# A change to a kernel

A Trainium2 kernel in raw Bass. Each change is traced through the code before it is run; then its result is given, and at the end why.

## The inputs

From the reference program:

~~~python
kernel_name = 'mk_flamingo_gated_d1_seqx_r8_3ce19a'
~~~

The reference program's inputs, by name, type and shape:

~~~text
x: float32 [64, 64, 128]
ctx_1024: float32 [64, 64, 128]
mask_Bx1xS2_if1: int32 [64, 1, 64]
g_xattn: float32 [1]
g_ffn: float32 [1]
L0_xattn_Wq: float32 [128, 128]
L0_xattn_bq: float32 [128]
L0_xattn_Wk: float32 [128, 128]
L0_xattn_bk: float32 [128]
L0_xattn_Wv: float32 [128, 128]
L0_xattn_bv: float32 [128]
L0_xattn_Wo: float32 [128, 128]
L0_xattn_bo: float32 [128]
L0_ffn_W1: float32 [8, 128, 512]
L0_ffn_b1: float32 [8, 512]
L0_ffn_W2: float32 [8, 512, 128]
L0_ffn_b2: float32 [8, 128]
L0_ffn_Wr: float32 [128, 8]
L0_ffn_br: float32 [8]
~~~

## The kernel

This version passes the check below. Parts that the changes do not touch are left out, as marked.

~~~python
import math
from contextlib import ExitStack
import numpy as np
import concourse.bass as bass
from concourse import mybir
F32 = mybir.dt.float32
F16 = mybir.dt.float16
I32 = mybir.dt.int32
ALU = mybir.AluOpType
ACT = mybir.ActivationFunctionType
AX = mybir.AxisListType
PE_ENGINE, SP_ENGINE = mybir.EngineType.PE, mybir.EngineType.SP
P = 128
B, S, D = 64, 64, 128
H, HD = 16, 8
T = B * S // P
NE, FF = 8, 512
FC = FF // P
NS = T + NE - 1
NA = 4
STK = 32
ROW_MASK = 25
MASKED = -60000.0
SCALE = 1.0 / math.sqrt(HD)
EPS = 1e-5
OUT_OF_RANGE = 8192
RING = 4
GOT = 6
W_SCALE = 64.0
QX = D + NE
ROW = 144
R_LOGIT, R_MEAN, R_VAR, R_STD, R_GATE, R_ID = 128, 136, 137, 138, 139, 140
CAP = 33 * P
SORTED = NE * CAP + P
GRP = 4
CHUNKS = ((0, 4), (4, 8), (8, 16), (16, 24), (24, 32))
GROUPS = ((0, 8), (8, 16), (16, 24), (24, 30), (30, 32))
LAST_LAG = 9
C_ID, C_COS, C_SIN, C_IOTA, C_REV, C_POW, C_EPS, NCF = 0, 128, 136, 144, 184, 192, 193, 194
K_ID, K_TRI, K_ONE, K_EXP, K_SEL, K_BASE, NCH = 0, 128, 256, 384, 1408, 2432, 2440
def constants():
    f = np.zeros((P, NCF), np.float32)
    h = np.zeros((P, NCH), np.float16)
    r = np.arange(P)
    f[:, C_ID:C_ID + P] = np.eye(P)
    half = HD // 2
    div = np.exp(np.arange(half, dtype=np.float32) * np.float32(-(math.log(10000.0) / half)))
    ang = (np.arange(S, dtype=np.float32)[:, None] * div[None, :]).astype(np.float32)
    cos, sin = np.cos(ang.astype(np.float64)), np.sin(ang.astype(np.float64))
    c = np.repeat(cos, 2, axis=1)
    s = np.stack([-sin, sin], axis=-1).reshape(S, HD)
    f[:, C_COS:C_COS + HD] = np.tile(c, (P // S, 1))
    f[:, C_SIN:C_SIN + HD] = np.tile(s, (P // S, 1))
    f[:, C_IOTA:C_IOTA + NS] = np.arange(NS)[None, :]
    f[:, C_REV:C_REV + NE] = NE - np.arange(NE)[None, :]
    f[:, C_POW] = -0.5
    f[:, C_EPS] = EPS
    h[:, K_ID:K_ID + P] = np.eye(P)
    h[:, K_TRI:K_TRI + P] = r[:, None] < r[None, :]
    h[:, K_ONE:K_ONE + P] = 1
    e = h[:, K_EXP:K_EXP + NE * P].reshape(P, NE, P)
    for i in range(NE):
        e[i, i, :] = 1
        e[32 + i, i, :] = 1
    sel = h[:, K_SEL:K_SEL + 8 * P].reshape(P, 8, P)
    for j in range(8):
        for hh in range(2):
            sel[2 * j + hh, j, S * hh:S * hh + S] = -1
    h[:, K_BASE:K_BASE + NE] = (CAP // P) * np.arange(NE)[None, :]
    ids = (P * np.arange(T)[None, :] + r[:, None]).astype(np.int32)
    return f, h, ids
def wait(eng, sem, n):
    if n > 0:
        eng.wait_ge(sem, n)
def alone(eng, passed):
    eng.sem_inc(passed, 1)
def build(nc, x, ctx_t, mask, g_x, g_f, Wq, bq, Wk, bk, Wv, bv, Wo, bo, W1, b1, W2, b2, Wr, br,
          x_t, WoN, const_f, const_h, const_i, rows, out):
    stack = ExitStack()
    with stack:
        def sb(name, shape, dt=F32):
            return stack.enter_context(nc.sbuf_tensor(name, shape, dt))
        def sem(name):
            return stack.enter_context(nc.semaphore(name))
        cf = sb("cf", [P, NCF])
# ... lines 86 to 123 left out
        br_bc = sb("br_bc", [P, NE])
# ... lines 125 to 132 left out
        x_all = sb("x_all", [P, T, ROW])
# ... lines 134 to 143 left out
        WIN = 2 * H * STK + 8
# ... lines 145 to 157 left out
        rvar2 = sb("rvar2", [P, T, 1])
        logit = sb("logit", [P, T, NE])
        lmax = sb("lmax", [P, T])
        ldif = sb("ldif", [P, T, NE])
        lexp = sb("lexp", [P, T, NE])
        lsum = sb("lsum", [P, T])
        gate = sb("gate", [P, T])
        eq = sb("eq", [P, T, NE])
        cand = sb("cand", [P, T, NE])
        cmax = sb("cmax", [P, T])
        oh = sb("oh", [P, T, NE], F16)
        ohsum = sb("ohsum", [P, len(GROUPS) + 1, NE], F16)
        ohpart = sb("ohpart", [P, len(GROUPS), NE])
        place = sb("place", [P, T, NE])
        dest = sb("dest", [P, T])
# ... lines 173 to 193 left out
        ps = [stack.enter_context(nc.psum_tensor(f"ps{i}", [P, 1024], F32)) for i in range(4)]
# ... lines 195 to 209 left out
        s_wq, s_wkv, s_wr, s_const, s_cf, s_mk, s_qb, s_kb, s_vo, s_late, s_bld, s_ids = (sem(n) for n in (
            "wq_loaded", "wkv_loaded", "wr_loaded", "const16_loaded", "const32_loaded", "mask_loaded", "query_bias_loaded",
            "key_bias_loaded", "output_weights_loaded", "late_weights_loaded", "expert_biases_loaded", "ids_loaded"))
        s_x = [sem(f"x_loaded{c}") for c in range(len(CHUNKS))]
        s_xt = [sem(f"x_transposed_loaded{c}") for c in range(len(CHUNKS))]
        s_ct = [sem(f"context_loaded{c}") for c in range(len(CHUNKS))]
        s_w1ld = [sem(f"w1_loaded{i}") for i in range(2)]
        s_w2ld, s_w1hi, s_w1lo = sem("w2_loaded"), sem("w1_hi_made"), sem("w1_lo_made")
        (s_avg, s_kz, s_z0, s_z1, s_bq, s_mn, s_mb, s_means, s_wc, s_ks, s_tg, s_prep, s_woT, s_c, s_cs, s_bh, s_idc,
         s_blank, s_warm, s_oh0, s_wow) = (sem(n) for n in (
             "averager_made", "kbd_zeroed", "biases_zeroed", "stacks_zeroed", "key_bias_split", "mask_steps", "mask_made",
             "means_made", "weights_centred", "key_weights_scaled", "gates_ready", "setup_steps", "output_weights_scaled",
             "output_bias_made", "output_bias_split", "expert_biases_split", "ids_copied", "blank_rows_made",
             "gelu_table_loaded", "count_base_ready", "output_router_scaled"))
        s_vz, s_v1, s_kz2, s_cz = sem("value_buffers_zeroed"), sem("value_ones_made"), sem("kbd_second_half_zeroed"), sem("output_bias_zeroed")
        s_wox, s_const2, s_idw, s_zb = sem("output_router_made"), sem("selectors_loaded"), sem("identity_copied"), sem("expert_biases_zeroed")
        kbd_ld = [sem(f"kbd_loaded{i}") for i in range(RING)]
        (bn_s, bn_a, rv1, rs1, qkv_done, qe_ev, lx_ev, k_ev, v_ev, rope1, rope2, rope_done, hi_done, lo_done, mrow,
         stk_done, kT_ev, qT_ev, s_done, mx_done, mxT_done, mxT_ev, st_done, p_rdy, pv_done, o_ev, oT_done, rden_done,
         on_done, onT_done, onT_ev, op_done, x2_done, bn2_s, bn2_a) = (sem(n) for n in (
             "stats", "mean_var", "var_eps", "rstd_made", "projected", "q_scaled", "router_part_copied", "k_copied", "v_copied",
             "rope_cos", "rope_sin", "rope_made", "hi_made", "lo_made", "mask_row_made", "stacks_transposed",
             "kT_copied", "qT_copied", "scores_made", "max_made", "max_transposed", "max_copied", "scoresT_made",
             "probs_made", "pv_made", "o_copied", "o_transposed", "rden_made", "o_normalised", "on_transposed", "on_copied",
             "attn_projected", "x2_made", "stats2", "mean_var2"))
        (g_var, g_std, g_step, g_dif, g_exp, g_oh, g_sum, g_rank, g_dest, g_gate, g_end, g_endi, g_off, g_te, g_read) = (
            sem(n) for n in (
                "route_var_eps", "route_rstd", "route_step", "route_differences", "route_exp", "route_onehot",
                "route_counted", "route_ranks", "route_places", "route_gates", "route_ends", "route_ends_copied",
                "tile_offsets", "tile_experts", "route_ranks_read"))
        g_sent, g_fill = sem("rows_scattered"), sem("blank_rows_stored")
        sp_passed, pool_passed, act_passed = sem("sp_passed"), sem("pool_passed"), sem("act_passed")
        f_z, f_T, f_hi, f_lo, f_h, f_gelu, f_y, f_fin = (sem(n) for n in (
            "ffn_normalised", "ffn_transposed", "ffn_hi", "ffn_lo", "ffn_hidden", "ffn_gelu", "ffn_y", "ffn_final"))
        f_got = [sem(f"ffn_loaded{i}") for i in range(GOT)]
        f_st = [sem(f"ffn_scattered{i}") for i in range(RING)]
        ct_d = ctx_t.rearrange("d (t n) -> d t n", n=P)
        xt_d = x_t.rearrange("d (t n) -> d t n", n=P)
        x_d = x.rearrange("b s d -> (b s) d").rearrange("(t p) d -> p t d", p=P)
        out_d = out.rearrange("b s d -> (b s) d")
        vec = lambda a: a.rearrange("(o n) -> o n", o=1)
        def chunk_of(t):
            return next(c for c, (a, b) in enumerate(CHUNKS) if a <= t < b)
        def heads(a, first, n):
            return a[:, first:first + n * STK].rearrange("p (h r) -> p h r", r=STK)
        def q_stack(par):
            return heads(stk[:, par, :], 0, H)
        def k_stack(par):
            return heads(stk[:, par, :], H * STK + 8, H)
        def over_h(a, n):
            return a.rearrange("p (o d) -> p o d", o=1).broadcast_to([P, n, HD])
        def pipeline(step):
            for i in range(T + LAST_LAG):
                step(i)
        def live(t):
            return 0 <= t < T
        GROUP_AT = {b - 1 + 6: g for g, (a, b) in enumerate(GROUPS)}
        STATS_AT = {i: (4 + 2 * i, 5 + 2 * i) if i < 4 else (i + 8,) for i in range(T - 8)}
        RSTD_AT = {1: 1, 3: 2, 7: 3, 11: 4, 15: 5, 19: 6, 23: 7}
        SCATTER_AT = {**{i: 1 for i in range(16, 32)}, 32: 3, 33: 3, 34: 2}
        EXPERT_AT = {4 + 3 * e: e for e in range(NE)}
        block = stack.enter_context(nc.Block())
        @block.sync
        def _(sp):
            sp.dma_start(wq_t[:, :], Wq).then_inc(s_wq, 16)
            sp.dma_start(wr_n[:, :], Wr).then_inc(s_wr, 16)
            a, b = CHUNKS[0]
            sp.dma_start(x_all[:, a:b, 0:D], x_d[:, a:b, :]).then_inc(s_x[0], 16)
            sp.dma_start(wk_t[:, :], Wk).then_inc(s_wkv, 16)
            sp.dma_start(mask_i[:, :], mask).then_inc(s_mk, 16)
# ... lines 280 to 284 left out
            a, b = CHUNKS[1]
            sp.dma_start(x_all[:, a:b, 0:D], x_d[:, a:b, :]).then_inc(s_x[1], 16)
            sp.dma_start(wo_t[:, :], Wo).then_inc(s_vo, 16)
            sp.dma_start(wo_n[:, :], WoN).then_inc(s_vo, 16)
# ... lines 289 to 291 left out
            sp.dma_start(gates[:, 1:2], vec(g_f).partition_broadcast(P)).then_inc(s_late, 16)
            sp.dma_start(br_bc[:, :], vec(br).partition_broadcast(P)).then_inc(s_late, 16)
            a, b = CHUNKS[2]
            sp.dma_start(x_all[:, a:b, 0:D], x_d[:, a:b, :]).then_inc(s_x[2], 16)
            def rows_of(c):
                a, b = CHUNKS[c]
                sp.dma_start(x_all[:, a:b, 0:D], x_d[:, a:b, :]).then_inc(s_x[c], 16)
            def columns_of(c):
                a, b = CHUNKS[c]
                sp.dma_start(xt_all[:, a:b, :], xt_d[:, a:b, :]).then_inc(s_xt[c], 16)
            def context_of(c):
                a, b = CHUNKS[c]
                sp.dma_start(ct_all[:, a:b, :], ct_d[:, a:b, :]).then_inc(s_ct[c], 16)
            def step(i):
                t = i - 1
                if live(t):
                    s, par = t % RING, t % 2
                    sp.wait_ge(kT_ev, t + 1)
                    alone(sp, sp_passed)
                    if t < RING:
                        sp.wait_ge(s_kz if t < 2 else s_kz2, 1)
                        alone(sp, sp_passed)
                    wait(sp, st_done, t - RING + 1)
                    alone(sp, sp_passed)
                    for g in range(4):
                        r = slice(STK * g, STK * g + STK)
                        sp.dma_start(kbd[r, s, g // 2, :, g % 2, :],
                                     kT[r, par, :, :].rearrange("p a (b k) -> p (a b) k", b=2)).then_inc(kbd_ld[s], 16)
                if i in (3, 9, 15):
                    columns_of(2 + (i - 3) // 6)
                if i in (5, 11, 17):
                    context_of(2 + (i - 5) // 6)
                if i in (6, 12):
                    rows_of(3 + (i - 6) // 6)
                if i == 2:
                    sp.dma_start(ids[:, :], const_i).then_inc(s_ids, 16)
                if i == 14:
                    sp.wait_ge(s_zb, 2)
                    alone(sp, sp_passed)
                    for r in (0, 32):
                        sp.dma_start(b1_f[r:r + NE, :], b1).then_inc(s_bld, 16)
                        sp.dma_start(b2_f[r:r + NE, :], b2).then_inc(s_bld, 16)
                if i in EXPERT_AT:
                    e = EXPERT_AT[i]
                    wait(sp, s_w1lo, e - 1)
                    alone(sp, sp_passed)
                    sp.dma_start(w1_f[:, e % 2, :], W1[e, :, :]).then_inc(s_w1ld[e % 2], 16)
                    sp.dma_start(w2_f[:, e, :, :], W2[e, :, :].rearrange("(c p) d -> p c d", p=P)).then_inc(s_w2ld, 16)
# ... lines 340 to 369 left out
        def _(pool):
# ... lines 371 to 374 left out
            def rstd_of(c):
                ts = slice(c * GRP, (c + 1) * GRP)
                pool.wait_ge(rv1, c + 1)
                pool.tensor_tensor(rstd[:, ts, :], rvar[:, ts, :],
                                   cf[:, C_POW:C_POW + 1].rearrange("p (o n) -> p o n", o=1).broadcast_to([P, GRP, 1]),
                                   ALU.pow).then_inc(rs1, 1)
            def rstd2_of(g):
                a, b = GROUPS[g]
                pool.wait_ge(g_var, g + 1)
                pool.tensor_tensor(x_all[:, a:b, R_STD:R_STD + 1], rvar2[:, a:b, :],
                                   cf[:, C_POW:C_POW + 1].rearrange("p (o n) -> p o n", o=1).broadcast_to([P, b - a, 1]),
                                   ALU.pow).then_inc(g_std, 1)
            rstd_of(0)
            sent = [0]
            def scatter():
                t = sent[0]
                g = next(n for n, (a, b) in enumerate(GROUPS) if a <= t < b)
                pool.wait_ge(g_dest, g + 1)
                pool.wait_ge(g_gate, g + 1)
                alone(pool, pool_passed)
                pool.indirect_dma_start(
                    out=rows, out_offset=bass.IndirectOffsetOnAxis(ap=dest_i[:, t:t + 1], axis=0),
                    in_=x_all[:, t, :], in_offset=None,
                    bounds_check=SORTED - 1, oob_is_err=False).then_inc(g_sent, 16)
                sent[0] += 1
            def step(i):
                t = i - 1
                if live(t):
                    par = t % 2
                    pool.wait_ge(hi_done, 2 * t + 2)
                    wait(pool, stk_done, t - 1)
                    f = rot[:, par, :].rearrange("p (h d) -> p h d", d=HD)
                    win = heads(stk[:, par, :], 0, 2 * H)
                    pool.tensor_tensor(win[:, :, 16:24], f, win[:, :, 8:16], ALU.subtract).then_inc(lo_done, 1)
                for _ in range(SCATTER_AT.get(i, 0)):
                    scatter()
                t = i
                if live(t):
                    par = t % 2
                    pool.wait_ge(qe_ev, t + 1)
                    pool.wait_ge(k_ev, t + 1)
                    wait(pool, hi_done, 2 * t - 2)
                    wait(pool, lo_done, t - 1)
                    f = qk[:, par, :].rearrange("p (h d) -> p h d", d=HD)
                    swapped = qk[:, par, :].rearrange("p (c two) -> p c two", two=2)[:, :, ::-1]
                    sin_p = sin_t.rearrange("p (o c two) -> p o c two", o=1, two=2).broadcast_to([P, 2 * H, HD // 2, 2])
                    pool.tensor_tensor(rot[:, par, :].rearrange("p (h d) -> p h d", d=HD), f, over_h(cos_t, 2 * H),
                                       ALU.mult).then_inc(rope1, 1)
                    pool.tensor_tensor(rot_s[:, par, :].rearrange("p (h c two) -> p h c two", c=HD // 2, two=2),
                                       qk[:, par, :].rearrange("p (h c two) -> p h c two", c=HD // 2, two=2)[:, :, :, ::-1],
                                       sin_p, ALU.mult).then_inc(rope2, 1)
                    pool.wait_ge(rope2, t + 1)
                    pool.tensor_tensor(rot[:, par, :], rot[:, par, :], rot_s[:, par, :], ALU.add).then_inc(rope_done, 1)
                if i in RSTD_AT:
                    rstd_of(RSTD_AT[i])
                if i == 4:
                    pool.memset(blank[:, :], 0.0).then_inc(s_blank, 1)
                    pool.wait_ge(s_blank, 1)
                    pool.memset(blank_i[:, R_ID:R_ID + 1], OUT_OF_RANGE).then_inc(s_blank, 1)
                    pool.memset(x_all[:, :, R_ID:ROW], 0.0).then_inc(s_idc, 1)
                if i in GROUP_AT:
                    rstd2_of(GROUP_AT[i])
# ... lines 437 to 450 left out
        def _(act):
# ... lines 452 to 454 left out
            act.dma_start(wkv[:, D:2 * D], Wv).then_inc(s_wkv, 16)
            act.dma_start(cf[:, :], const_f).then_inc(s_cf, 16)
            act.dma_start(ch[:, 0:K_EXP + P], const_h[:, 0:K_EXP + P]).then_inc(s_const, 16)
            a, b = CHUNKS[1]
# ... lines 459 to 462 left out
            def step(i):
# ... lines 464 to 475 left out
                if live(t):
                    par, s = t % 2, t % RING
                    act.wait_ge(qe_ev, t + 1)
                    act.activation(x_all[:, t, R_LOGIT:R_LOGIT + NE], ps_lx, ACT.Copy).then_inc(lx_ev, 1)
                    if t == 0:
                        act.wait_ge(s_mb, 2)
# ... lines 482 to 522 left out
                if i - 2 in GROUP_AT:
                    g = GROUP_AT[i - 2]
                    a, b = GROUPS[g]
                    act.wait_ge(g_dif, g + 1)
                    act.activation(lexp[:, a:b, :], ldif[:, a:b, :], ACT.Exp).then_inc(g_exp, 1)
            pipeline(step)
            act.activation(warm[:, :], gates[:, :], ACT.Gelu).then_inc(s_warm, 1)
            def ffn(i):
                t = i
                if t < NS:
                    act.wait_ge(f_T, t + 1)
                    wait(act, f_h, t - 1)
                    act.activation(gT[:, t % 2, 0, :], bank[t % 2][:, 0:P], ACT.Copy).then_inc(f_hi, 1)
                t = i - 1
                if 0 <= t < NS:
                    act.wait_ge(f_h, t + 1)
                    wait(act, f_y, t - 1)
                    act.activation(hT[:, t % 2, :, :].rearrange("p c n -> p (c n)"), bank[2 + t % 2], ACT.Gelu,
                                   scale=1.0 / W_SCALE).then_inc(f_gelu, 1)
# ... lines 542 to 544 left out
        def _(pe):
            pe.wait_ge(s_wq, 16)
            pe.wait_ge(s_wr, 16)
            pe.wait_ge(s_avg, 1)
            pe.matmul(bank[0][:, 0:D], avg[:, :], wq_t[:, :], start=True, stop=True)
            pe.matmul(bank[0][:, D:QX], avg[:, :], wr_n[:, :], start=True, stop=True).then_inc(s_means, 1)
            def rank_of(g):
                a, b = GROUPS[g]
                n = b - a
                pe.wait_ge(g_oh, g + 1)
                pe.wait_ge(g_sum, g + 1)
                pe.wait_ge(x2_done, min(T, b + 2))
                o = ps_rank[:, 0:n * NE].rearrange("p (t e) -> p t e", e=NE)
                pe.matmul(o, tri_h, oh[:, a:b, :], start=True, stop=False)
                for m in range(n - 1):
                    k = n - 1 - m
                    pe.matmul(o[:, m + 1:n, :], ones_h,
                              oh[:, a + m:a + m + 1, :].broadcast_to([P, k, NE]), start=False, stop=False)
                mm = pe.matmul(o, ones_h, ohsum[:, g:g + 1, :].broadcast_to([P, n, NE]), start=False, stop=True)
                if g == len(GROUPS) - 1:
                    mm = pe.matmul(ps_end, ones_h, ohsum[:, g + 1, :], start=True, stop=True)
                mm.then_inc(g_rank, 1)
            def step(i):
# ... lines 568 to 602 left out
                    pe.wait_ge(v_ev, t * 4 + 4)
                    wait(pe, on_done, t)
                    for b in range(2):
                        for j in range(8):
                            r = 32 * (j % 4)
                            c = (j // 4) * P + b * S
                            mm = pe.matmul(ps_o[r:r + 32, c:c + S], vx[:, s, b, j, :], pr[:, par, j, b, :],
                                           start=True, stop=True)
                    mm.then_inc(pv_done, 1)
                if i - 2 in GROUP_AT:
                    rank_of(GROUP_AT[i - 2])
                t = i - 5
                if live(t):
                    if t == 0:
                        pe.wait_ge(s_cs, 2)
                    pe.wait_ge(on_done, t + 1)
                    wait(pe, x2_done, t)
                    if i - 2 in GROUP_AT:
                        pe.wait_ge(g_read, GROUP_AT[i - 2] + 1)
                    pe.transpose(ps_onT, on[:, t % 2, :], ident).then_inc(onT_done, 1)
                t = i - 2
                if live(t):
                    s = t % RING
                    pe.wait_ge(kbd_ld[s], (t // RING) * 64 + 64)
                    pe.wait_ge(qT_ev, t + 1)
                    wait(pe, mx_done, t)
                    for a in range(NA):
                        for b in range(2):
# ... lines 631 to 664 left out
                if live(t):
                    pe.wait_ge(mx_done, t + 1)
                    pe.wait_ge(qT_ev, min(T, t + 2))
                    wait(pe, mxT_ev, t)
                    pe.transpose(ps_mx, mx[:, t % 2, :], ident_h).then_inc(mxT_done, 1)
# ... lines 670 to 680 left out
            def ffn(i):
                if i % 8 == 0 and i < NS:
                    n = min(8, NS - i)
                    regs = nc.values_load_multi_w_load_instructions(
                        te_i[0:1, i:i + n], engines=[PE_ENGINE], min_val=0, max_val=NE - 1,
                        skip_runtime_bounds_check_because="the number of an expert is a sum of seven comparisons, so 0 to 7")[1]
                    experts.update({i + m: r for m, r in enumerate(regs)})
                t = i
                if t < NS:
                    pe.wait_ge(f_z, t + 1)
                    wait(pe, f_lo, t - 1)
                    pe.transpose(bank[t % 2][:, 0:P], z[:, t % 2, :], ident).then_inc(f_T, 1)
                t = i - 1
                if 0 <= t < NS:
                    e, par = experts[t], t % 2
                    pe.wait_ge(f_lo, t + 1)
                    wait(pe, f_gelu, t - 1)
                    for c in range(FC):
                        o = bank[2 + par][:, P * c:P * c + P]
                        w_h = w1_h[:, bass.ds(e, 1), P * c:P * c + P].rearrange("p o n -> p (o n)")
                        w_l = w1_l[:, bass.ds(e, 1), P * c:P * c + P].rearrange("p o n -> p (o n)")
                        one = exp_h[:, bass.ds(e, 1), :].rearrange("p o n -> p (o n)")
                        pe.matmul(o, b1_h[:, P * c:P * c + P], one, start=True, stop=False)
                        pe.matmul(o, w_h, gT[:, par, 0, :], start=False, stop=False)
                        pe.matmul(o, w_h, gT[:, par, 1, :], start=False, stop=False)
                        mm = pe.matmul(o, w_l, gT[:, par, 0, :], start=False, stop=True)
                    mm.then_inc(f_h, 1)
                t = i - 2
                if 0 <= t < NS:
                    e, par = experts.pop(t), t % 2
                    pe.wait_ge(f_gelu, t + 1)
                    wait(pe, f_fin, t - 1)
                    o = bank[4 + par][:, 0:D]
                    one = exp_h[:, bass.ds(e, 1), :].rearrange("p o n -> p (o n)")
                    pe.matmul(o, one, b2_h[:, :], start=True, stop=False)
                    for c in range(FC):
                        mm = pe.matmul(o, hT[:, par, c, :], w2_f[:, bass.ds(e, 1), c, :].rearrange("p o n -> p (o n)"),
                                       start=False, stop=(c == FC - 1))
                    mm.then_inc(f_y, 1)
# ... lines 720 to 722 left out
        def _(dve):
# ... lines 724 to 732 left out
            def stats_of(t):
                if t == CHUNKS[chunk_of(t)][0]:
                    dve.wait_ge(s_x[chunk_of(t)], 16)
                dve.bn_stats(st6[:, t % 2, :], x_all[:, t, 0:D]).then_inc(bn_s, 1)
                dve.wait_ge(bn_s, t + 1)
                dve.bn_aggr(mv[:, t, :], st6[:, t % 2, :]).then_inc(bn_a, 1)
                if t % GRP == GRP - 1:
                    dve.wait_ge(bn_a, t + 1)
                    ts = slice(t + 1 - GRP, t + 1)
                    dve.tensor_scalar(rvar[:, ts, :], mv[:, ts, 1:2], EPS, None, ALU.add).then_inc(rv1, 1)
            for t in range(GRP):
                stats_of(t)
# ... lines 745 to 752 left out
            up, low = slice(0, 64), slice(32, 64)
            dve.tensor_scalar(bk_h[up, :], bk_f[up, :], W_SCALE, None, ALU.mult).then_inc(s_bq, 1)
            dve.wait_ge(s_bq, 1)
            dve.scalar_tensor_tensor(out=bk_h[low, :], in0=bk_f[low, :], scalar=W_SCALE, in1=bk_h[low, :],
                                     op0=ALU.mult, op1=ALU.subtract).then_inc(s_bq, 1)
            dve.wait_ge(s_mk, 16)
            dve.tensor_copy(mask_f[:, :], mask_i[:, :]).then_inc(s_mn, 1)
            dve.wait_ge(s_mn, 1)
            dve.tensor_scalar(mask_f[:, :], mask_f[:, :], 0.0, None, ALU.not_equal).then_inc(s_mn, 1)
            dve.wait_ge(s_mn, 2)
            dve.tensor_scalar(mask_b[:, :], mask_f[:, :], 1.0, -MASKED, ALU.subtract, ALU.mult).then_inc(s_mb, 1)
            dve.tensor_scalar(mask_s[:, :], mask_f[:, :], 1.0 / W_SCALE, None, ALU.mult).then_inc(s_mb, 1)
            def output_bias():
                dve.wait_ge(s_cf, 16)
                dve.wait_ge(s_vo, 64)
                dve.tensor_copy(id_wr[:, 0:P], ident).then_inc(s_idw, 1)
                dve.tensor_tensor(c_tmp[:, :], wo_n[:, :], bv_bc[:, :], ALU.mult).then_inc(s_prep, 1)
                dve.wait_ge(s_prep, 1)
                dve.tensor_reduce(c_col[:, 0:1], c_tmp[:, :], AX.X, ALU.add).then_inc(s_prep, 1)
                dve.wait_ge(s_prep, 2)
                dve.tensor_scalar(c_col[:, 1:2], c_col[:, 0:1], bo_col[:, :], None, ALU.add).then_inc(s_prep, 1)
                dve.wait_ge(s_prep, 3)
                dve.wait_ge(s_tg, 1)
                dve.tensor_scalar(c_col[:, 2:3], c_col[:, 1:2], tg[:, 0:1], None, ALU.mult).then_inc(s_prep, 1)
                dve.wait_ge(s_prep, 4)
                dve.tensor_scalar(c_bc[:, :], ones_h, c_col[:, 2:3], None, ALU.mult).then_inc(s_prep, 1)
                dve.tensor_scalar(wo_x[:, 0:D], wo_t[:, :], tg[:, 0:1], None, ALU.mult).then_inc(s_wow, 1)
                dve.wait_ge(s_wox, 1)
                dve.tensor_scalar(wo_x[:, D:QX], bank[4][:, 0:NE], tg[:, 0:1], None, ALU.mult).then_inc(s_wow, 1)
            def output_bias_halves():
                dve.wait_ge(s_c, 1)
                dve.wait_ge(s_cz, 1)
                dve.tensor_copy(c_h[up, :], bank[4][up, P:P + QX]).then_inc(s_cs, 1)
                dve.wait_ge(s_cs, 1)
                dve.tensor_tensor(c_h[low, :], bank[4][low, P:P + QX], c_h[low, :], ALU.subtract).then_inc(s_cs, 1)
            def expert_biases():
                dve.wait_ge(s_bld, 64)
                dve.tensor_scalar(b1_h[:, :], b1_f[:, :], W_SCALE, None, ALU.mult).then_inc(s_bh, 1)
                dve.tensor_copy(b2_h[:, :], b2_f[:, :]).then_inc(s_bh, 1)
                dve.wait_ge(s_bh, 2)
                lo = slice(32, 32 + NE)
                dve.scalar_tensor_tensor(out=b1_h[lo, :], in0=b1_f[lo, :], scalar=W_SCALE, in1=b1_h[lo, :],
                                         op0=ALU.mult, op1=ALU.subtract).then_inc(s_bh, 1)
                dve.tensor_tensor(b2_h[lo, :], b2_f[lo, :], b2_h[lo, :], ALU.subtract).then_inc(s_bh, 1)
            steps = [0]
            def then(ins):
                steps[0] += 1
                ins.then_inc(g_step, 1)
                dve.wait_ge(g_step, steps[0])
            def over_e(a, n):
                return a.rearrange("p (t o) -> p t o", o=1).broadcast_to([P, n, NE])
            def over_t(a, n):
                return a.rearrange("p (o e) -> p o e", o=1).broadcast_to([P, n, NE])
            def route_var(g):
                a, b = GROUPS[g]
                dve.wait_ge(bn2_a, b)
                dve.tensor_scalar(rvar2[:, a:b, :], x_all[:, a:b, R_VAR:R_VAR + 1], EPS, None, ALU.add).then_inc(g_var, 1)
            def route_onehot(g):
                a, b = GROUPS[g]
                n = b - a
                ts = slice(a, b)
                if g == 0:
                    dve.wait_ge(s_late, 48)
                    dve.wait_ge(s_cf, 16)
                dve.wait_ge(g_std, g + 1)
                then(dve.tensor_tensor(logit[:, ts, :], x_all[:, ts, R_LOGIT:R_LOGIT + NE],
                                       x_all[:, ts, R_STD:R_STD + 1].broadcast_to([P, n, NE]), ALU.mult))
                then(dve.tensor_tensor(logit[:, ts, :], logit[:, ts, :], over_t(br_bc[:, :], n), ALU.add))
                then(dve.tensor_reduce(lmax[:, ts], logit[:, ts, :], AX.X, ALU.max))
                dve.tensor_tensor(ldif[:, ts, :], logit[:, ts, :], over_e(lmax[:, ts], n), ALU.subtract).then_inc(g_dif, 1)
                then(dve.tensor_tensor(eq[:, ts, :], logit[:, ts, :], over_e(lmax[:, ts], n), ALU.is_equal))
                then(dve.tensor_tensor(cand[:, ts, :], eq[:, ts, :], over_t(cf[:, C_REV:C_REV + NE], n), ALU.mult))
                then(dve.tensor_reduce(cmax[:, ts], cand[:, ts, :], AX.X, ALU.max))
                dve.tensor_tensor(oh[:, ts, :], cand[:, ts, :], over_e(cmax[:, ts], n), ALU.is_equal).then_inc(g_oh, 1)
                dve.wait_ge(g_oh, g + 1)
                then(dve.tensor_reduce(ohpart[:, g, :], oh[:, ts, :].rearrange("p t e -> p e t"), AX.X, ALU.add))
                dve.tensor_tensor(ohsum[:, g + 1, :], ohsum[:, g, :], ohpart[:, g, :], ALU.add).then_inc(g_sum, 1)
            def route_places(g):
                a, b = GROUPS[g]
                n = b - a
                ts = slice(a, b)
                dve.wait_ge(g_rank, g + 1)
                dve.tensor_tensor(place[:, ts, :], ps_rank[:, 0:n * NE].rearrange("p (t e) -> p t e", e=NE),
                                  oh[:, ts, :], ALU.mult).then_inc(g_read, 1)
                dve.wait_ge(g_read, g + 1)
                then(dve.tensor_reduce(dest[:, ts], place[:, ts, :], AX.X, ALU.add))
                dve.tensor_copy(dest_i[:, ts], dest[:, ts]).then_inc(g_dest, 1)
                if g == len(GROUPS) - 1:
                    dve.tensor_copy(end_i[:, :], ps_end).then_inc(g_endi, 1)
                    then(dve.tensor_copy(end_f[:, :], ps_end))
            def route_gates(g):
                a, b = GROUPS[g]
                ts = slice(a, b)
                dve.wait_ge(g_exp, g + 1)
                then(dve.tensor_reduce(lsum[:, ts], lexp[:, ts, :], AX.X, ALU.add))
                then(dve.reciprocal(gate[:, ts], lsum[:, ts]))
                dve.tensor_scalar(x_all[:, ts, R_GATE], gate[:, ts], tg[:, 1:2], None, ALU.mult).then_inc(g_gate, 1)
            def tile_tables():
                then(dve.scalar_tensor_tensor(out=n_f[:, :], in0=base_h, scalar=-float(P), in1=end_f[:, :],
                                              op0=ALU.mult, op1=ALU.add))
                then(dve.tensor_scalar(n_f[:, :], n_f[:, :], float(P - 1), None, ALU.add))
                then(dve.tensor_copy(n_i[:, 0, :], n_f[:, :]))
                then(dve.tensor_scalar(n_i[:, 1, :], n_i[:, 0, :], 7, None, ALU.arith_shift_right))
                then(dve.tensor_copy(base[:, 0, 5:4 + NE], n_i[:, 1, 0:NE - 1]))
                then(dve.tensor_scalar(jump[:, 0:NE - 1], base[:, 0, 5:4 + NE], -float(P), float(CAP), ALU.mult, ALU.add))
                for n in range(3):
                    d = 1 << n
                    p, q = base[:, n % 2, :], base[:, 1 - n % 2, :]
                    then(dve.tensor_tensor(q[:, 4:4 + NE], p[:, 4:4 + NE], p[:, 4 - d:4 - d + NE], ALU.add))
                def og(a):
                    return a.rearrange("p (o n) -> p o n", o=1).broadcast_to([1, NS, NE - 1])
                then(dve.tensor_tensor(te_c[:, :, :],
                                       cf[0:1, C_IOTA:C_IOTA + NS].rearrange("p (n o) -> p n o", o=1).broadcast_to([1, NS, NE - 1]),
                                       og(base[0:1, 1, 5:4 + NE]), ALU.is_ge))
                then(dve.tensor_tensor(off_c[:, :, :], te_c[:, :, :], og(jump[0:1, 0:NE - 1]), ALU.mult))
                then(dve.tensor_reduce(off_f[:, 0, :], off_c[:, :, :], AX.X, ALU.add))
                then(dve.scalar_tensor_tensor(out=off_f[:, 1, :], in0=cf[0:1, C_IOTA:C_IOTA + NS], scalar=float(P),
                                              in1=off_f[:, 0, :], op0=ALU.mult, op1=ALU.add))
                then(dve.tensor_scalar(off_f[:, 2, :], off_f[:, 1, :], end_f[0:1, NE - 1:NE], None, ALU.min))
                dve.tensor_copy(off_i[:, :], off_f[:, 2, :]).then_inc(g_off, 1)
                then(dve.tensor_reduce(te_f[:, :], te_c[:, :, :], AX.X, ALU.add))
                dve.tensor_copy(te_i[:, :], te_f[:, :]).then_inc(g_te, 1)
            def step(i):
                t = i - 5
                if live(t):
                    dve.wait_ge(oT_done, t + 1)
                    wait(dve, on_done, t - 1)
                    o_ps = ps_oT.rearrange("p (h c) -> p h c", c=16)
                    dve.reciprocal(rden[:, t % 2, :], o_ps[:, :, HD]).then_inc(rden_done, 1)
                    dve.wait_ge(rden_done, t + 1)
                    wait(dve, onT_done, t - 1)
                    dve.tensor_tensor(on[:, t % 2, :].rearrange("p (h d) -> p h d", d=HD), o_ps[:, :, 0:HD],
                                      rden[:, t % 2, :].rearrange("p (h o) -> p h o", o=1).broadcast_to([P, H, HD]),
                                      ALU.mult).then_inc(on_done, 1)
                if i - 3 in EXPERT_AT:
                    e = EXPERT_AT[i - 3]
                    dve.wait_ge(s_w1hi, e + 1)
                    dve.scalar_tensor_tensor(out=w1_l[:, e, :], in0=w1_f[:, e % 2, :], scalar=W_SCALE,
                                             in1=w1_h[:, e, :], op0=ALU.mult, op1=ALU.subtract).then_inc(s_w1lo, 1)
                t = i
                if live(t):
                    if t == 0:
                        dve.wait_ge(s_qb, 16)
                    dve.wait_ge(rs1, t // GRP + 1)
                    dve.wait_ge(qkv_done, t + 1)
                    wait(dve, rope2, t - 1)
                    dve.scalar_tensor_tensor(out=qk[:, t % 2, 0:D], in0=ps_q, scalar=rstd[:, t, :], in1=bq_bc[:, :],
                                             op0=ALU.mult, op1=ALU.add).then_inc(qe_ev, 1)
                t = i - 6
                if live(t):
                    dve.wait_ge(op_done, t + 1)
                    dve.wait_ge(lx_ev, t + 1)
                    dve.tensor_tensor(x_all[:, t, 0:QX], ps_op, x_all[:, t, 0:QX], ALU.add).then_inc(x2_done, 1)
                if i - 2 in GROUP_AT:
                    route_places(GROUP_AT[i - 2])
                t = i - 1
                if live(t):
                    dve.wait_ge(stk_done, t + 1)
                    if t >= 2:
                        dve.wait_ge(kbd_ld[(t - 2) % RING], ((t - 2) // RING + 1) * 64)
                    dve.tensor_copy(kT[:, t % 2, :, :].rearrange("p a n -> p (a n)"), ps_stk[:, NA * P:2 * NA * P]
                                    ).then_inc(kT_ev, 1)
                for t in STATS_AT.get(i, ()):
                    stats_of(t)
                t = i - 2
                if live(t):
                    dve.wait_ge(s_done, t + 1)
                    wait(dve, mxT_done, t - 1)
                    dve.tensor_reduce(mx[:, t % 2, 0:H], ps_s[:, :].rearrange("p (h k) -> p h k", k=S), AX.X, ALU.max
                                      ).then_inc(mx_done, 1)
                t = i
                if live(t):
                    par = t % 2
                    dve.wait_ge(rope_done, t + 1)
                    wait(dve, stk_done, t - 1)
                    win = heads(stk[:, par, :], 0, 2 * H)
                    f = rot[:, par, :].rearrange("p (h d) -> p h d", d=HD)
                    q_f, k_f = (f[:, w * H:w * H + H, :].rearrange("p h (o d) -> p h o d", o=1).broadcast_to([P, H, 2, HD])
                                for w in range(2))
                    dve.tensor_copy(win[:, 0:H, 0:16].rearrange("p h (c d) -> p h c d", c=2), q_f).then_inc(hi_done, 1)
# ... lines 933 to 935 left out
                if live(t):
                    dve.wait_ge(x2_done, t + 1)
                    dve.bn_stats(st6b[:, t % 2, :], x_all[:, t, 0:D]).then_inc(bn2_s, 1)
                    dve.wait_ge(bn2_s, t + 1)
                    dve.bn_aggr(x_all[:, t, R_MEAN:R_MEAN + 2], st6b[:, t % 2, :]).then_inc(bn2_a, 1)
                if i == 3:
                    dve.memset(c_h[:, :], 0.0).then_inc(s_cz, 1)
# ... lines 943 to 949 left out
                if i == 8:
                    dve.wait_ge(s_ids, 16)
                    dve.wait_ge(s_idc, 1)
                    dve.tensor_copy(x_int[:, :, R_ID], ids[:, :]).then_inc(s_idc, 1)
                    dve.wait_ge(s_const2, 16)
                    dve.tensor_copy(ohsum[:, 0, :], base_h).then_inc(s_oh0, 1)
                    dve.memset(base[:, :, :], 0.0).then_inc(s_oh0, 1)
                if i in GROUP_AT:
                    route_var(GROUP_AT[i])
                if i - 1 in GROUP_AT:
                    route_onehot(GROUP_AT[i - 1])
                if i - 2 in GROUP_AT:
                    route_gates(GROUP_AT[i - 2])
            pipeline(step)
            tile_tables()
            def ffn(i):
                t = i
                if t < NS:
                    s = t % GOT
                    dve.wait_ge(f_got[s], 16 * (t // GOT + 1))
                    wait(dve, f_T, t - 1)
                    dve.tensor_scalar(z[:, t % 2, :], got[:, s, 0:D], got[:, s, R_MEAN:R_MEAN + 1],
                                      got[:, s, R_STD:R_STD + 1], ALU.subtract, ALU.mult).then_inc(f_z, 1)
                t = i - 1
                if 0 <= t < NS:
                    dve.wait_ge(f_hi, t + 1)
                    wait(dve, f_h, t - 1)
                    dve.tensor_tensor(gT[:, t % 2, 1, :], bank[t % 2][:, 0:P], gT[:, t % 2, 0, :], ALU.subtract
                                      ).then_inc(f_lo, 1)
                t = i - 3
                if 0 <= t < NS:
                    s = t % RING
                    dve.wait_ge(f_y, t + 1)
                    wait(dve, f_st[s], 16 * (t // RING))
                    dve.scalar_tensor_tensor(out=fin[:, s, :], in0=bank[4 + t % 2][:, 0:D],
                                             scalar=got[:, t % GOT, R_GATE:R_GATE + 1], in1=got[:, t % GOT, 0:D],
                                             op0=ALU.mult, op1=ALU.add).then_inc(f_fin, 1)
            for i in range(NS + 3):
                ffn(i)
_INS = ['x', 'ctx_1024', 'mask_Bx1xS2_if1', 'g_xattn', 'g_ffn', 'L0_xattn_Wq', 'L0_xattn_bq', 'L0_xattn_Wk',
        'L0_xattn_bk', 'L0_xattn_Wv', 'L0_xattn_bv', 'L0_xattn_Wo', 'L0_xattn_bo', 'L0_ffn_W1', 'L0_ffn_b1',
        'L0_ffn_W2', 'L0_ffn_b2', 'L0_ffn_Wr', 'L0_ffn_br']
def kernel(**inputs):
# ... lines 993 to 1003 left out
    for name in _INS + ["x_t", "WoN"] + list(tables):
        a = np.ascontiguousarray(laid[name] if name in laid else inputs[name])
        arrays[f"in_{name}"] = a
        args.append(nc.dram_tensor(f"in_{name}", a.shape, mybir.dt.from_np(a.dtype), kind="ExternalInput").ap())
    rows = nc.dram_tensor("rows", (SORTED, ROW), F32, kind="Internal").ap()
    out = nc.dram_tensor("out_0", (B, S, D), F32, kind="ExternalOutput").ap()
# ... lines 1010 to 1013 left out
~~~

## The check

Each version is built for the chip and then run in the instruction-level simulator with its race detector on. The run must end, and the outputs must be finite and agree with the reference within bounds. A version can fail by a data race, a semaphore race, a deadlock, NaN or inf, wrong values, a read of memory that it has not written, or a refusal by the build. The simulator fills memory that was never written with NaN and refuses most reads of bytes that still belong to an earlier tile.

## Change 1, to the kernel above

~~~diff
--- before.py
+++ after.py
@@ -35,7 +35,7 @@
 GRP = 4
 CHUNKS = ((0, 4), (4, 8), (8, 16), (16, 24), (24, 32))
 GROUPS = ((0, 8), (8, 16), (16, 24), (24, 30), (30, 32))
-LAST_LAG = 9
+LAST_LAG = 10
 C_ID, C_COS, C_SIN, C_IOTA, C_REV, C_POW, C_EPS, NCF = 0, 128, 136, 144, 184, 192, 193, 194
 K_ID, K_TRI, K_ONE, K_EXP, K_SEL, K_BASE, NCH = 0, 128, 256, 384, 1408, 2432, 2440
 def constants():
@@ -237,6 +237,9 @@
                 "route_var_eps", "route_rstd", "route_step", "route_differences", "route_exp", "route_onehot",
                 "route_counted", "route_ranks", "route_places", "route_gates", "route_ends", "route_ends_copied",
                 "tile_offsets", "tile_experts", "route_ranks_read"))
+        (r_scaled, r_logit, r_max, r_cand, r_first, r_part, r_dest, r_sum, r_recip) = (sem(n) for n in (
+            "route_scaled", "route_logits", "route_max", "route_candidates", "route_first", "route_part", "route_dest",
+            "route_exp_sum", "route_exp_reciprocal"))
         g_sent, g_fill = sem("rows_scattered"), sem("blank_rows_stored")
         sp_passed, pool_passed, act_passed = sem("sp_passed"), sem("pool_passed"), sem("act_passed")
         f_z, f_T, f_hi, f_lo, f_h, f_gelu, f_y, f_fin = (sem(n) for n in (
@@ -266,7 +269,7 @@
         GROUP_AT = {b - 1 + 6: g for g, (a, b) in enumerate(GROUPS)}
         STATS_AT = {i: (4 + 2 * i, 5 + 2 * i) if i < 4 else (i + 8,) for i in range(T - 8)}
         RSTD_AT = {1: 1, 3: 2, 7: 3, 11: 4, 15: 5, 19: 6, 23: 7}
-        SCATTER_AT = {**{i: 1 for i in range(16, 32)}, 32: 3, 33: 3, 34: 2}
+        SCATTER_AT = {**{i: 1 for i in range(17, 33)}, 33: 3, 34: 3, 35: 2}
         EXPERT_AT = {4 + 3 * e: e for e in range(NE)}
         block = stack.enter_context(nc.Block())
         @block.sync
@@ -553,7 +556,7 @@
                 n = b - a
                 pe.wait_ge(g_oh, g + 1)
                 pe.wait_ge(g_sum, g + 1)
-                pe.wait_ge(x2_done, min(T, b + 2))
+                pe.wait_ge(x2_done, min(T, b + 3))
                 o = ps_rank[:, 0:n * NE].rearrange("p (t e) -> p t e", e=NE)
                 pe.matmul(o, tri_h, oh[:, a:b, :], start=True, stop=False)
                 for m in range(n - 1):
@@ -609,16 +612,16 @@
                             mm = pe.matmul(ps_o[r:r + 32, c:c + S], vx[:, s, b, j, :], pr[:, par, j, b, :],
                                            start=True, stop=True)
                     mm.then_inc(pv_done, 1)
-                if i - 2 in GROUP_AT:
-                    rank_of(GROUP_AT[i - 2])
+                if i - 3 in GROUP_AT:
+                    rank_of(GROUP_AT[i - 3])
                 t = i - 5
                 if live(t):
                     if t == 0:
                         pe.wait_ge(s_cs, 2)
                     pe.wait_ge(on_done, t + 1)
                     wait(pe, x2_done, t)
-                    if i - 2 in GROUP_AT:
-                        pe.wait_ge(g_read, GROUP_AT[i - 2] + 1)
+                    if i - 3 in GROUP_AT:
+                        pe.wait_ge(g_read, GROUP_AT[i - 3] + 1)
                     pe.transpose(ps_onT, on[:, t % 2, :], ident).then_inc(onT_done, 1)
                 t = i - 2
                 if live(t):
@@ -803,49 +806,83 @@
                 return a.rearrange("p (t o) -> p t o", o=1).broadcast_to([P, n, NE])
             def over_t(a, n):
                 return a.rearrange("p (o e) -> p o e", o=1).broadcast_to([P, n, NE])
+            def group(g):
+                a, b = GROUPS[g]
+                return slice(a, b), b - a
             def route_var(g):
-                a, b = GROUPS[g]
-                dve.wait_ge(bn2_a, b)
-                dve.tensor_scalar(rvar2[:, a:b, :], x_all[:, a:b, R_VAR:R_VAR + 1], EPS, None, ALU.add).then_inc(g_var, 1)
-            def route_onehot(g):
-                a, b = GROUPS[g]
-                n = b - a
-                ts = slice(a, b)
+                ts, n = group(g)
+                dve.wait_ge(bn2_a, GROUPS[g][1])
+                dve.tensor_scalar(rvar2[:, ts, :], x_all[:, ts, R_VAR:R_VAR + 1], EPS, None, ALU.add).then_inc(g_var, 1)
+            def route_scaled(g):
+                ts, n = group(g)
+                dve.wait_ge(g_std, g + 1)
+                dve.tensor_tensor(logit[:, ts, :], x_all[:, ts, R_LOGIT:R_LOGIT + NE],
+                                  x_all[:, ts, R_STD:R_STD + 1].broadcast_to([P, n, NE]), ALU.mult).then_inc(r_scaled, 1)
+            def route_logits(g):
+                ts, n = group(g)
                 if g == 0:
                     dve.wait_ge(s_late, 48)
                     dve.wait_ge(s_cf, 16)
-                dve.wait_ge(g_std, g + 1)
-                then(dve.tensor_tensor(logit[:, ts, :], x_all[:, ts, R_LOGIT:R_LOGIT + NE],
-                                       x_all[:, ts, R_STD:R_STD + 1].broadcast_to([P, n, NE]), ALU.mult))
-                then(dve.tensor_tensor(logit[:, ts, :], logit[:, ts, :], over_t(br_bc[:, :], n), ALU.add))
-                then(dve.tensor_reduce(lmax[:, ts], logit[:, ts, :], AX.X, ALU.max))
+                dve.wait_ge(r_scaled, g + 1)
+                dve.tensor_tensor(logit[:, ts, :], logit[:, ts, :], over_t(br_bc[:, :], n), ALU.add).then_inc(r_logit, 1)
+            def route_max(g):
+                ts, n = group(g)
+                dve.wait_ge(r_logit, g + 1)
+                dve.tensor_reduce(lmax[:, ts], logit[:, ts, :], AX.X, ALU.max).then_inc(r_max, 1)
+            def route_dif(g):
+                ts, n = group(g)
+                dve.wait_ge(r_max, g + 1)
                 dve.tensor_tensor(ldif[:, ts, :], logit[:, ts, :], over_e(lmax[:, ts], n), ALU.subtract).then_inc(g_dif, 1)
-                then(dve.tensor_tensor(eq[:, ts, :], logit[:, ts, :], over_e(lmax[:, ts], n), ALU.is_equal))
-                then(dve.tensor_tensor(cand[:, ts, :], eq[:, ts, :], over_t(cf[:, C_REV:C_REV + NE], n), ALU.mult))
-                then(dve.tensor_reduce(cmax[:, ts], cand[:, ts, :], AX.X, ALU.max))
+            def route_cand(g):
+                ts, n = group(g)
+                dve.wait_ge(g_dif, g + 1)
+                dve.scalar_tensor_tensor(out=cand[:, ts, :], in0=ldif[:, ts, :], scalar=0.0,
+                                         in1=over_t(cf[:, C_REV:C_REV + NE], n), op0=ALU.is_ge, op1=ALU.mult
+                                         ).then_inc(r_cand, 1)
+            def route_first(g):
+                ts, n = group(g)
+                dve.wait_ge(r_cand, g + 1)
+                dve.tensor_reduce(cmax[:, ts], cand[:, ts, :], AX.X, ALU.max).then_inc(r_first, 1)
+            def route_onehot(g):
+                ts, n = group(g)
+                dve.wait_ge(r_first, g + 1)
                 dve.tensor_tensor(oh[:, ts, :], cand[:, ts, :], over_e(cmax[:, ts], n), ALU.is_equal).then_inc(g_oh, 1)
+            def route_part(g):
+                ts, n = group(g)
                 dve.wait_ge(g_oh, g + 1)
-                then(dve.tensor_reduce(ohpart[:, g, :], oh[:, ts, :].rearrange("p t e -> p e t"), AX.X, ALU.add))
+                dve.tensor_reduce(ohpart[:, g, :], oh[:, ts, :].rearrange("p t e -> p e t"), AX.X, ALU.add
+                                  ).then_inc(r_part, 1)
+            def route_count(g):
+                dve.wait_ge(r_part, g + 1)
+                wait(dve, g_sum, g)
                 dve.tensor_tensor(ohsum[:, g + 1, :], ohsum[:, g, :], ohpart[:, g, :], ALU.add).then_inc(g_sum, 1)
-            def route_places(g):
-                a, b = GROUPS[g]
-                n = b - a
-                ts = slice(a, b)
+            def route_place(g):
+                ts, n = group(g)
                 dve.wait_ge(g_rank, g + 1)
                 dve.tensor_tensor(place[:, ts, :], ps_rank[:, 0:n * NE].rearrange("p (t e) -> p t e", e=NE),
                                   oh[:, ts, :], ALU.mult).then_inc(g_read, 1)
+            def route_dest(g):
+                ts, n = group(g)
                 dve.wait_ge(g_read, g + 1)
-                then(dve.tensor_reduce(dest[:, ts], place[:, ts, :], AX.X, ALU.add))
+                dve.tensor_reduce(dest[:, ts], place[:, ts, :], AX.X, ALU.add).then_inc(r_dest, 1)
+            def route_index(g):
+                ts, n = group(g)
+                dve.wait_ge(r_dest, g + 1)
                 dve.tensor_copy(dest_i[:, ts], dest[:, ts]).then_inc(g_dest, 1)
                 if g == len(GROUPS) - 1:
                     dve.tensor_copy(end_i[:, :], ps_end).then_inc(g_endi, 1)
                     then(dve.tensor_copy(end_f[:, :], ps_end))
+            def route_sum(g):
+                ts, n = group(g)
+                dve.wait_ge(g_exp, g + 1)
+                dve.tensor_reduce(lsum[:, ts], lexp[:, ts, :], AX.X, ALU.add).then_inc(r_sum, 1)
+            def route_recip(g):
+                ts, n = group(g)
+                dve.wait_ge(r_sum, g + 1)
+                dve.reciprocal(gate[:, ts], lsum[:, ts]).then_inc(r_recip, 1)
             def route_gates(g):
-                a, b = GROUPS[g]
-                ts = slice(a, b)
-                dve.wait_ge(g_exp, g + 1)
-                then(dve.tensor_reduce(lsum[:, ts], lexp[:, ts, :], AX.X, ALU.add))
-                then(dve.reciprocal(gate[:, ts], lsum[:, ts]))
+                ts, n = group(g)
+                dve.wait_ge(r_recip, g + 1)
                 dve.tensor_scalar(x_all[:, ts, R_GATE], gate[:, ts], tg[:, 1:2], None, ALU.mult).then_inc(g_gate, 1)
             def tile_tables():
                 then(dve.scalar_tensor_tensor(out=n_f[:, :], in0=base_h, scalar=-float(P), in1=end_f[:, :],
@@ -873,6 +910,7 @@
                 then(dve.tensor_reduce(te_f[:, :], te_c[:, :, :], AX.X, ALU.add))
                 dve.tensor_copy(te_i[:, :], te_f[:, :]).then_inc(g_te, 1)
             def step(i):
+                before, after, third = (GROUP_AT.get(i - n) for n in (1, 2, 3))
                 t = i - 5
                 if live(t):
                     dve.wait_ge(oT_done, t + 1)
@@ -884,6 +922,10 @@
                     dve.tensor_tensor(on[:, t % 2, :].rearrange("p (h d) -> p h d", d=HD), o_ps[:, :, 0:HD],
                                       rden[:, t % 2, :].rearrange("p (h o) -> p h o", o=1).broadcast_to([P, H, HD]),
                                       ALU.mult).then_inc(on_done, 1)
+                if after is not None:
+                    route_dif(after)
+                if third is not None:
+                    route_sum(third)
                 if i - 3 in EXPERT_AT:
                     e = EXPERT_AT[i - 3]
                     dve.wait_ge(s_w1hi, e + 1)
@@ -903,8 +945,10 @@
                     dve.wait_ge(op_done, t + 1)
                     dve.wait_ge(lx_ev, t + 1)
                     dve.tensor_tensor(x_all[:, t, 0:QX], ps_op, x_all[:, t, 0:QX], ALU.add).then_inc(x2_done, 1)
-                if i - 2 in GROUP_AT:
-                    route_places(GROUP_AT[i - 2])
+                if after is not None:
+                    route_cand(after)
+                if third is not None:
+                    route_place(third)
                 t = i - 1
                 if live(t):
                     dve.wait_ge(stk_done, t + 1)
@@ -912,14 +956,32 @@
                         dve.wait_ge(kbd_ld[(t - 2) % RING], ((t - 2) // RING + 1) * 64)
                     dve.tensor_copy(kT[:, t % 2, :, :].rearrange("p a n -> p (a n)"), ps_stk[:, NA * P:2 * NA * P]
                                     ).then_inc(kT_ev, 1)
+                if before is not None:
+                    route_scaled(before)
+                if after is not None:
+                    route_first(after)
+                if third is not None:
+                    route_dest(third)
                 for t in STATS_AT.get(i, ()):
                     stats_of(t)
+                if before is not None:
+                    route_logits(before)
+                if after is not None:
+                    route_onehot(after)
+                if third is not None:
+                    route_index(third)
                 t = i - 2
                 if live(t):
                     dve.wait_ge(s_done, t + 1)
                     wait(dve, mxT_done, t - 1)
                     dve.tensor_reduce(mx[:, t % 2, 0:H], ps_s[:, :].rearrange("p (h k) -> p h k", k=S), AX.X, ALU.max
                                       ).then_inc(mx_done, 1)
+                if before is not None:
+                    route_max(before)
+                if after is not None:
+                    route_part(after)
+                if third is not None:
+                    route_recip(third)
                 t = i
                 if live(t):
                     par = t % 2
@@ -956,10 +1018,10 @@
                     dve.memset(base[:, :, :], 0.0).then_inc(s_oh0, 1)
                 if i in GROUP_AT:
                     route_var(GROUP_AT[i])
-                if i - 1 in GROUP_AT:
-                    route_onehot(GROUP_AT[i - 1])
-                if i - 2 in GROUP_AT:
-                    route_gates(GROUP_AT[i - 2])
+                if after is not None:
+                    route_count(after)
+                if third is not None:
+                    route_gates(third)
             pipeline(step)
             tile_tables()
             def ffn(i):
~~~

### Trace

1. Hunks, in order.
 - `LAST_LAG` 9 to 10: every pipeline runs i = 0..41.
 - Nine semaphores `r_scaled` … `r_recip`.
 - `SCATTER_AT` moves one step later: 17..32 once each, then 3, 3, 2.
 - `rank_of` waits `x2_done` at `min(T, b + 3)`. Its call and the `g_read` wait move from `i - 2` to `i - 3`.
 - The three routing functions are split into fifteen small ones. `eq` drops out, and `cand` comes from `ldif` by `is_ge`, `mult`.
 - DVE `step` spreads those pieces over steps +1 (`before`), +2 (`after`) and +3 (`third`).

2. Trip counts. `GROUP_AT` = {13:0, 21:1, 29:2, 35:3, 37:4}. The last piece runs at 37+3 = 40, inside 0..41. Step 41 meets no group, and the printed tiles are all past 31. At step 38, `before` is group 4, `after` is GROUP_AT.get(36) = None and `third` is group 3. At 39 only `after` = 4 is set; at 40 only `third` = 4. Groups never get out of order on any counter.

3. Does every consumer on DVE wait for its producer? The Trainium skill warns that a DVE read after a DVE write needs a semaphore.
 - Scaled → `r_scaled` → logits → `r_logit` → max → `r_max` → dif → `g_dif` → cand → `r_cand` → first → `r_first` → onehot → `g_oh` → part → `r_part` → count.
 - Place → `g_read` → dest → `r_dest` → index.
 - Sum → `r_sum` → recip → `r_recip` → gates.
 - Each counter gets one increment per group from DVE and is waited at g+1, so no foreign increment can meet it. `route_count` also waits `wait(dve, g_sum, g)` for the previous row.
 - For g = 0 that wait is empty, and row 0 comes from `tensor_copy(ohsum[:, 0, :], base_h)` at step 8. The count is at step 15, with many DVE self-waits such as `bn2_s` between them on the strict FIFO queue. No link is missing.

4. Is data written before its first read? `route_cand` reads `cf`; `route_logits(0)` waits `s_cf` one step earlier. `br_bc` waits `s_late` 48 in the same place. `route_scaled` reads R_LOGIT and R_STD. `g_std` follows `g_var`, which follows `bn2_a` at b, and each `bn_stats` there waits `x2_done`. The SBUF routing buffers are sliced per group, so there group 4 overwrites nothing of group 3.

5. Values: does `ldif >= 0` equal the old `eq`? `lmax` is the maximum of the same fp32 `logit`, so `ldif` is 0 where equal and negative elsewhere. `is_ge` gives 1 or 0 and `mult` by C_REV gives the same candidates. The operands are full-partition SBUF tensors starting at partition 0, so no quadrant mismatch arises. ACT reads `ldif` for Exp while DVE also reads it; nobody writes. Same result.

6. Pool against DVE at group 0. Pool step 13 ends with `rstd2_of(0)`, waiting `g_var` 1 from the end of DVE step 13. DVE step 14 now waits `g_std` 1 in mid-step instead of at the end. Could Pool step 13 need the later half of DVE step 14? Its rope(13) must finish before DVE step 13's `wait_ge(rope_done, t + 1)`, so only `rstd2_of` is left. Pool step 35 first scatters, which needs DVE step 32 only. Closed.

7. Scatters. Tiles 0..7 go at Pool steps 17..24 and need `g_dest`, `g_gate` ≥ 1, from DVE step 16. Tiles 8..15 at 25..32 need DVE step 24. Tiles 16..23 at 33..35 need DVE step 32. The sum is 16+8 = 24, as before; the remaining eight are sent in lines left out. DVE step 16 asks Pool for `rope_done` 17, made in Pool step 16. No circle with Pool step 17.

8. Is there a circle among PE, DVE and ACT? PE step 16 waits `g_oh`, `g_sum` ≥ 1 (DVE step 15) and `x2_done` ≥ 11, tile 10, at DVE step 16. Ahead of that add, DVE step 16 now has `route_sum(0)`, waiting `g_exp` 1 from the end of ACT step 15. So PE's rank hangs on ACT step 15, which is new. Could ACT step 15 need PE work after that rank? Formerly DVE's end of step 15 already waited `g_exp` 1, and PE step 16's onT transpose needs `on_done` 12 from DVE step 16. Thus PE from that transpose onward already came after ACT step 15. The rank stands immediately before it, so no new back edge is possible there.

9. The other new edge: ACT's Exp at step 15 waits `g_dif` 1, now at DVE step 15 behind on(10). That needs `oT_done` 11. The ACT lines feeding `o_ev` are left out. The Exp is the last instruction of ACT step 15, so a circle would need o's copy for tile 10 to stand in ACT step 16 or later. Nothing printed suggests so; a little doubt stays.

10. PSUM reuse of `ps_rank`. PE step 16 writes after x2(10), and the transpose of tile 11 waits `g_read` 1. DVE issues `route_place(0)` after x2(10), waiting `g_rank` 1. Relative to PE's step this is the old arrangement: tile i-6 added, tile i-5 not yet transposed. For g = 2, b+3 = 27 and tile 26 is added at DVE step 32, matching PE step 32.
 For groups 3 and 4, at 38 and 40, i-5 is not live and no `g_read` wait is emitted. Does group 4's rank overwrite group 3's unread ranks? It waits `g_oh` ≥ 5, issued at DVE step 39, while `route_dest(3)` at step 38 waited `g_read` ≥ 4. That closes it. The bank map itself is left out.

11. The tail. `route_index(4)` at step 40 reads `ps_end` after `route_place` waited `g_rank` 5, and that increment sits on the `ps_end` matmul. `then` waits for `end_f` before `tile_tables`. `steps` still counts only the `then` calls, which match `g_step`.

12. Build limits. The printed semaphores come to about 138; nine more give 147 against 256 per NeuronCore, as the Trainium skill states it. Their name strings do not repeat printed ones. No SBUF or PSUM is added.

13. Weighing. The riskiest new access is group 4's rank over the bank DVE reads for group 3, closed by `dve.wait_ge(g_read, g + 1)` in `route_dest` ahead of the group-4 `g_oh`. The riskiest wait is `route_sum` ahead of x2, closed by the earlier order of ACT step 15 before the onT transpose. Doubt remains over hidden ACT lines only. The forecast is a pass.

Verdict before the run: it passes the check (chance of passing: 86 in 100).

### Result

The version passed the check. It also gave the right result on a Trainium2 chip.

## Why change 1 passed

A near version deadlocked:

~~~text
DeadlockException: Deadlock detected!
simulate(): machine quiescent with 8 timeline(s) still parked — deadlock:
  Core 0: DVE waits for PL, PL waits for DVE.
  Core 0: DVE is stuck at I-9561 (EventSemaphore, just before kernel.py:994): rope_made (Sem176) is 16 and must be >= 17. PL I-1065 (TensorTensor, kernel.py:430) would add 1, but comes 7 instructions after I-1054, where PL is stuck; 15 more instructions would add to it.
[cut]
~~~

From that version to this one:

~~~diff
--- before.py
+++ after.py
@@ -270,5 +270,5 @@
         STATS_AT = {i: (4 + 2 * i, 5 + 2 * i) if i < 4 else (i + 8,) for i in range(T - 8)}
         RSTD_AT = {1: 1, 3: 2, 7: 3, 11: 4, 15: 5, 19: 6, 23: 7}
-        SCATTER_AT = {**{i: 1 for i in range(16, 32)}, 32: 3, 33: 3, 34: 2}
+        SCATTER_AT = {**{i: 1 for i in range(17, 33)}, 33: 3, 34: 3, 35: 2}
         EXPERT_AT = {4 + 3 * e: e for e in range(NE)}
         block = stack.enter_context(nc.Block())
~~~

The easiest place to break was Pool's first scatter for group 0. `route_index` increments `g_dest` and `route_gates` increments `g_gate` for that group in DVE step 16, since `GROUP_AT` puts group 0 at 13 and `third` is 13 + 3. `route_gates` ends that step, behind `dve.wait_ge(rope_done, t + 1)` with t = 16, so 17.

Pool gives that 17th `rope_done` in its own step 16, but its `step` calls `scatter()` before the rope multiplies. The near version's `range(16, 32)` therefore made Pool wait for `g_gate` 1 ahead of the rope that DVE needed before making it. The message shows this: `rope_made` "is 16 and must be >= 17", with the incrementing Pool instruction I-1065 7 instructions after I-1054, where Pool is stuck. Which semaphore held Pool is cut; it is likely `g_gate`, since `route_index` precedes the rope wait.

`range(17, 33)` puts the scatter one Pool step after the rope. The original kernel could use 16 because its `route_gates` for group 0 ran in DVE step 15. The rule, from the code and the message: on in-order queues a wait must not stand ahead of work its own signal depends on.

The trace in hindsight. The forecast was right. Step 7 decided it: tiles 0 to 7 go at Pool steps 17 to 24 and need DVE step 16, which asks for `rope_done` 17 from Pool step 16. The recount agrees, as do 24 printed scatters and 138 + 9 = 147 semaphores. 

Step 9 rested partly on left-out ACT lines behind `o_ev`; the run ended, which settles its doubt about a circle through the Exp. Step 10 left the bank map unseen, and the race detector reported nothing on that run. Step 7 did not trace the last eight scatters, which are left out.

To carry over. When routing work is moved a step later on one engine, recount the first step at which another engine waits for it, and check that no instruction queued behind that wait is needed to produce the signal.
